# A change to a kernel

A Trainium2 kernel in Tile for eight cores. Each change is traced through the code before it is run; then its result is given, and at the end why.

## The inputs

From the reference program:

~~~python
kernel_name = 'mk_adaln_d1_jaxref_r8_2129ae'
~~~

The reference program's inputs, by name, type and shape, before any split over the cores:

~~~text
L0_attn_x: bfloat16 [32, 256, 128]
L0_attn_conv_w: bfloat16 [4, 1, 128]
L0_attn_conv_b: bfloat16 [128]
L0_attn_Wp: bfloat16 [128, 128]
L0_attn_bp: bfloat16 [128]
L0_attn_Ws: bfloat16 [128, 64]
L0_attn_bs: bfloat16 [64]
L0_attn_A_log: bfloat16 [64]
L0_attn_dt_log: bfloat16 [64]
L0_attn_Wo: bfloat16 [64, 128]
L0_attn_bo: bfloat16 [128]
L0_ffn_Wr: bfloat16 [128, 64]
L0_ffn_br: bfloat16 [64]
L0_ffn_Wup: bfloat16 [64, 128, 32]
L0_ffn_bup: bfloat16 [64, 32]
L0_ffn_Wgate: bfloat16 [64, 128, 32]
L0_ffn_bgate: bfloat16 [64, 32]
L0_ffn_Wdown: bfloat16 [64, 32, 128]
L0_ffn_bdown: bfloat16 [64, 128]
L0_c: bfloat16 [32, 128]
L0_wmod: bfloat16 [128, 768]
~~~

## The kernel

This version passes the check below.

~~~python
from contextlib import ExitStack
import numpy as np
import concourse.bass as bass
from concourse import mybir
from concourse.libnrt import PhysicalAddress
from concourse.replica_groups import get_dma_mask_from_physical, logical_to_physical_core_id
F32 = mybir.dt.float32
BF = mybir.dt.bfloat16
I32 = mybir.dt.int32
AF = mybir.ActivationFunctionType
OP = mybir.AluOpType
AX = mybir.AxisListType
ET = mybir.EngineType
GRID = [-2.2, -1.5, -0.8, -0.5, -0.2, -0.13, -0.075, -0.048,
        -0.015, 0.019, 0.063, 0.2, 0.3, 0.46, 1.0, 1.9]
K = len(GRID)
KV, KP = 9, 1
GROUPS = [list(range(8))]
HALVED = 11
DIRECT = (2, 5, 8, 10)
LAST = ((14, 1), (15, 1))
LNEXP = "natural_log_exp_and_others"
SILU = "silu_and_others"
def input_shard_spec():
    eight = ("core_a", "core_b", "hbm")
    return {"L0_attn_x": (eight, None, None), "L0_c": (eight, None)}
def kernel(tc, ins, outs):
    nc = tc.nc
    V, S, G, T = nc.vector, nc.scalar, nc.gpsimd, nc.tensor
    out = outs[0]
    x = ins["L0_attn_x"]
    with tc.sbuf_pool(name="w", bufs=1) as wp, tc.sbuf_pool(name="rot", bufs=3) as rot, \
            ExitStack() as stack, tc.tile_pool(name="dr", bufs=1, space=bass.MemoryType.DRAM) as dr, \
            tc.manual_schedule(engines={ET.PE, ET.Activation, ET.DVE, ET.Pool, ET.SP}):
        def sb(name, shape, dt=F32):
            return wp.tile(shape, dt, name=name)
        psa = tc.psum_pool(name="psa", bufs=1)
        pools = [psa.__enter__()]
        def bank(name, n=512, dt=F32, tag="a", bufs=7):
            return pools[0].tile([128, n], dt, name=name, tag=tag, bufs=bufs)
        def big(name, x=False):
            if x:
                return pools[2].tile([128, 2, 512], F32, name=name, tag="bigx", bufs=1)
            return pools[1].tile([128, 2, 512], F32, name=name, tag="big", bufs=2)
        def one(name):
            return pools[3].tile([128, 512], F32, name=name, tag="one", bufs=2)
        def small(name, n=512, dt=F32):
            return pools[1].tile([128, n], dt, name=name, tag="sm", bufs=2) if len(pools) > 1 else bank(name, n, dt)
        def row(name):
            return ins[name].rearrange("(o n) -> o n", o=1)
        class Gather:
            def __init__(self, dst):
                self.dst = dst
                self.ctx = tc.collective(replica_groups=GROUPS, shared_outs=[dst], sems=1)
                self.cc = self.ctx.__enter__()
                self.n = 0
            def send(self, dst, src):
                self.cc.remote_dma_broadcast_einops(dst, src, remote_sem=self.cc.sems[0], repeat="R p f -> S p R f")
                self.n += 16
            def wait(self):
                self.cc.wait_inc(self.cc.sems[0], self.n, acquire=[self.dst])
                self.ctx.__exit__(None, None, None)
        y, a = nc.sync, nc.scalar
        rowsA = sb("rowsA", [16, 128], BF)
        V.memset(rowsA[:], 0.0)
        epst = sb("epst", [128, 1])
        V.memset(epst[:], 1e-5)
        xs = sb("xs", [128, 4, 2, 128], BF)
        rowsB = sb("rowsB", [32, 128], BF)
        rowsC = sb("rowsC", [4, 128], BF)
        wmod = sb("wmod", [128, 768], BF)
        wpj = sb("wpj", [128, 2, 64], BF)
        ws = sb("ws", [128, 64], BF)
        wo2 = sb("wo2", [128, 128], BF)
        wr = sb("wr", [128, 64], BF)
        br1 = sb("br1", [1, 64], BF)
        bob = sb("bob", [1, 128], BF)
        bdn = sb("bdn", [128, 128], BF)
        wup = sb("wup", [128, 16, 4, 32], BF)
        wgt = sb("wgt", [128, 16, 4, 32], BF)
        wdn = sb("wdn", [128, 16, 128], BF)
        for half, eng in ((0, y), (1, a)):
            eng.dma_start(out=xs[:, 2 * half:2 * half + 2].rearrange("p b j d -> p b (j d)"),
                          in_=x[2 * half:2 * half + 2].rearrange("b (p j) d -> p b (j d)", j=2))
        a.dma_start(out=rowsC[:], in_=ins["L0_c"][:, :])
        S.preload_act_table_set(LNEXP)
        y.dma_start(out=wmod[:], in_=ins["L0_wmod"][:, :])
        y.dma_start(out=rowsA[0:4, :], in_=ins["L0_attn_conv_w"].rearrange("k o d -> (k o) d"))
        y.dma_start(out=rowsA[4:5, :], in_=row("L0_attn_conv_b"))
        y.dma_start(out=rowsA[5:7, 0:64], in_=ins["L0_attn_bp"].rearrange("(c n) -> c n", c=2))
        y.dma_start(out=rowsA[7:8, 0:64], in_=row("L0_attn_bs"))
        y.dma_start(out=rowsA[8:9, 0:64], in_=row("L0_attn_A_log"))
        y.dma_start(out=rowsA[9:10, 0:64], in_=row("L0_attn_dt_log"))
        y.dma_start(out=wpj[:], in_=ins["L0_attn_Wp"].rearrange("d (c n) -> d c n", c=2))
        y.dma_start(out=ws[:], in_=ins["L0_attn_Ws"][:, :])
        y.dma_start(out=wo2[0:64, :], in_=ins["L0_attn_Wo"][:, :])
        y.dma_start(out=wo2[64:128, :], in_=ins["L0_attn_Wo"][:, :])
        y.dma_start(out=bob[:], in_=row("L0_attn_bo"))
        y.dma_start(out=br1[:], in_=row("L0_ffn_br"))
        y.dma_start(out=wr[:], in_=ins["L0_ffn_Wr"][:, :])
        y.dma_start(out=rowsB[0:16, :].rearrange("g (e h) -> g e h", e=4), in_=ins["L0_ffn_bup"].rearrange("(e g) h -> g e h", e=4))
        y.dma_start(out=rowsB[16:32, :].rearrange("g (e h) -> g e h", e=4), in_=ins["L0_ffn_bgate"].rearrange("(e g) h -> g e h", e=4))
        for e in range(4):
            sl = slice(e * 16, e * 16 + 16)
            y.dma_start(out=wup[:, :, e, :], in_=ins["L0_ffn_Wup"][sl].rearrange("g d h -> d g h"))
            y.dma_start(out=wgt[:, :, e, :], in_=ins["L0_ffn_Wgate"][sl].rearrange("g d h -> d g h"))
        for e in range(4):
            y.dma_start(out=wdn[e * 32:e * 32 + 32], in_=ins["L0_ffn_Wdown"][e * 16:e * 16 + 16].rearrange("g h d -> h g d"))
        for h in range(2):
            y.dma_start(out=bdn[h * 64:h * 64 + 64, :], in_=ins["L0_ffn_bdown"][:, :])
        iot = sb("iot", [128, 128], I32)
        G.iota(iot[:], [[1, 128]], base=128, channel_multiplier=-1)
        ones1 = sb("ones1", [1, 512], BF)
        G.memset(ones1[:], 1.0)
        warm = sb("warm", [128, 512], BF)
        G.memset(warm[:], 0.0)
        hT = sb("hT", [128, 4, 260], BF)
        G.memset(hT[:, :, 0:3], 0.0)
        addc = sb("addc", [128, 24])
        G.memset(addc[:], 0.0)
        G.memset(addc[:, 4:8], 1.0)
        G.memset(addc[:, 12:16], 1.0)
        onesf = sb("onesf", [128, 128])
        G.memset(onesf[:], 1.0)
        identb = sb("identb", [128, 128], BF)
        V.tensor_scalar(identb[:], iot[:], 128.0, None, OP.is_equal)
        m64 = sb("m64", [128, 128], I32)
        V.tensor_single_scalar(m64[:], iot[:], 63, OP.bitwise_and)
        hsum = sb("hsum", [128, 128], F32)
        V.tensor_scalar(hsum[:], m64[:], 0.0, None, OP.is_equal)
        identf = sb("identf", [128, 128], F32)
        V.tensor_scalar(identf[:], iot[:], 128.0, None, OP.is_equal)
        def ln_stats(mv, st, src):
            for i in range(4):
                V.bn_stats(st[:, i, :], src(i))
            for i in range(4):
                V.bn_aggr(mv[:, i, :], st[:, i, :])
        def ln_rs(rs, mv):
            S.activation(rs[:], mv[:, :, 1], AF.Ln, bias=epst[:, 0:1])
            S.activation(rs[:], rs[:], AF.Exp, scale=-0.5)
        def ln_nm(nm, mv, rs):
            V.scalar_tensor_tensor(nm[:], mv[:, :, 0], -1.0, rs[:], OP.mult, OP.mult)
        L = {}
        for n, k in (("a", 8), ("b0", 4), ("b1", 4)):
            L[n] = (sb("mv" + n, [128, k, 2]), sb("st" + n, [128, k, 6]), sb("rs" + n, [128, k]), sb("nm" + n, [128, k]))
        wps = bank("wps", tag="heat", bufs=1)
        def heat(n):
            for i in range(n):
                T.matmul(wps[:], lhsT=warm[:, 0:128], rhs=warm[:], start=True, stop=True)
        def bn(mv, st, src):
            for i in range(4):
                V.bn_stats(st[:, i, :], src(i))
        def aggr(mv, st):
            for i in range(4):
                V.bn_aggr(mv[:, i, :], st[:, i, :])
        mv, st, rs, nm = L["a"]
        heat(5)
        cpc = small("cpc", 4, BF)
        T.transpose(cpc[:, 0:4], rowsC[:], identb[0:4, 0:4])
        cT = sb("cT", [128, 4])
        sil = sb("sil", [128, 4])
        for i in range(8):
            V.bn_stats(st[:, i, :], xs[:, i // 2, i % 2, :])
            if i == 6:
                V.tensor_copy(cT[:], cpc[:, 0:4])
        S.activation(sil[:], cT[:], AF.Exp, scale=-1.0)
        for i in range(8):
            V.bn_aggr(mv[:, i, :], st[:, i, :])
        ln_rs(rs, mv)
        V.tensor_scalar(sil[:], sil[:], 1.0, None, OP.add)
        V.reciprocal(sil[:], sil[:])
        V.tensor_tensor(sil[:], sil[:], cT[:], OP.mult)
        ln_nm(nm, mv, rs)
        wmf = sb("wmf", [128, 768])
        for i in range(3):
            G.tensor_copy(wmf[:, i * 256:i * 256 + 256], wmod[:, i * 256:i * 256 + 256])
        mps = small("mps", 24)
        order = (0, 1, 3, 4, 2, 5)
        def modmm(js):
            for j in js:
                q = order[j]
                T.matmul(mps[:, 4 * j:4 * j + 4], lhsT=wmf[:, q * 128:(q + 1) * 128], rhs=sil[:], start=True, stop=True)
        heat(4)
        modmm((0, 1))
        modc = sb("modc", [128, 24])
        xh = sb("xh", [128, 8, 128], BF)
        ptA = [bank(f"ptA{i}", 512, BF) for i in range(2)]
        def norm(eng, dst, src, rs, nm, i):
            if eng is S:
                S.activation(dst, src, AF.Identity, scale=rs[:, i:i + 1], bias=nm[:, i:i + 1])
            else:
                eng.tensor_scalar(dst, src, rs[:, i:i + 1], nm[:, i:i + 1], OP.mult, OP.add)
        for i in range(8):
            norm((V, S, V, G)[i % 4], xh[:, i, :], xs[:, i // 2, i % 2, :], rs, nm, i)
        V.tensor_tensor(modc[:, 0:8], mps[:, 0:8], addc[:, 0:8], OP.add)
        def tA(i):
            b = i // 2
            T.transpose(ptA[b % 2][:, (b // 2) * 256 + (i % 2) * 128:(b // 2) * 256 + (i % 2) * 128 + 128],
                        xh[:, i, :], identb[:])
        heat(1)
        for i in range(4):
            tA(i)
        heat(1)
        cpa = small("cpa", 16, BF)
        T.transpose(cpa[:, 0:16], rowsA[:], identb[0:16, 0:16])
        for i in range(4, 8):
            tA(i)
        mpg = small("mpg", 16)
        def modmm2(js):
            for j in js:
                T.matmul(mpg[:, 4 * j - 8:4 * j - 4], lhsT=wmf[:, order[j] * 128:(order[j] + 1) * 128], rhs=sil[:], start=True, stop=True)
        modmm2((4, 5))
        cols = sb("cols", [128, 16])
        V.tensor_copy(cols[:], cpa[:, 0:16])
        wpk = sb("wpk", [128, 4, 2, 64], BF)
        cbcol = sb("cbcol", [128, 1], BF)
        for k in (0, 1):
            G.tensor_scalar(wpk[:, k], wpj[:], cols[:, k:k + 1], 0.0, OP.mult, OP.add)
        V.tensor_copy(cbcol[:], cols[:, 4:5])
        for k in (2, 3):
            V.tensor_scalar(wpk[:, k], wpj[:], cols[:, k:k + 1], None, OP.mult)
        for b in range(4):
            src = ptA[b % 2][:, (b // 2) * 256:(b // 2) * 256 + 256].rearrange("d (j p) -> d p j", j=2)
            dst = hT[:, b, 3:259].rearrange("d (p j) -> d p j", j=2)
            if b % 2 == 0:
                S.activation(dst, src, AF.Identity, scale=modc[:, 4 + b:5 + b], bias=modc[:, b:b + 1])
            else:
                V.tensor_scalar(dst, src, modc[:, 4 + b:5 + b], modc[:, b:b + 1], OP.mult, OP.add)
        S.preload_act_table_set("softplus")
        gcl = sb("gcl", [128, 8])
        gtm = sb("gtm", [128, 8])
        pB = [small("pB"), small("pC")]
        pU = small("pU")
        def proj(dst, w, k0, kn):
            for half in range(2):
                for k in range(kn):
                    T.matmul(dst[half * 64:half * 64 + 64], lhsT=w(k),
                             rhs=hT[:, 2 * half:2 * half + 2, k0 + k:k0 + k + 256],
                             start=(k == 0), stop=(k == kn - 1))
        bps = small("bps", 7)
        T.matmul(bps[:, 0:5], lhsT=hsum[:], rhs=cols[:, 5:10], start=True, stop=True)
        for c in range(2):
            for half in range(2):
                T.matmul(bps[half * 64:half * 64 + 64, 5 + c:6 + c], lhsT=wpj[:, c, :], rhs=cbcol[:], start=True, stop=True)
        heat(1)
        proj(pB[0][:], lambda k: wpk[:, k, 0, :], 0, 4)
        proj(pU[:], lambda k: ws[:], 3, 1)
        V.tensor_copy(modc[:, 16:24], mpg[:, 8:16])
        vec = sb("vec", [128, 7])
        V.tensor_copy(vec[:], bps[:, 0:7])
        V.tensor_scalar(gtm[:], modc[:, 16:24], 0.0, 2.0, OP.is_ge, OP.mult)
        V.scalar_tensor_tensor(gcl[:], modc[:, 16:24], -1.0, modc[:, 16:24], OP.mult, OP.max)
        bcv = sb("bcv", [128, 2])
        V.tensor_tensor(bcv[:], vec[:, 5:7], vec[:, 0:2], OP.add)
        V.tensor_scalar(gcl[:], gcl[:], 0.25, None, OP.max)
        V.scalar_tensor_tensor(gcl[:], gtm[:], -1.0, gcl[:], OP.add, OP.mult)
        gbd = dr.tile([4, 128], F32, name="gbd")
        gbr = sb("gbr", [128, 4, 128])
        y.dma_start(out=gbd[:].rearrange("b d -> d b"), in_=gcl[:, 4:8])
        y.dma_start(out=gbr[:], in_=gbd[:].unsqueeze(0).to_broadcast([128, 4, 128]))
        dg = sb("dg", [128, 4, 128])
        for b in range(4):
            (G if b < 2 else V).tensor_scalar(dg[:, b, :], identf[:], gcl[:, b:b + 1], 0.0, OP.mult, OP.add)
        gps = small("gps")
        for b in range(4):
            T.matmul(gps[:, b * 128:(b + 1) * 128], lhsT=onesf[:], rhs=dg[:, b, :], start=True, stop=True)
        proj(pB[1][:], lambda k: wpk[:, k, 1, :], 0, 4)
        modmm2((2, 3))
        spl = sb("spl", [128, 2])
        S.activation(spl[:], vec[:, 3:5], AF.Softplus)
        dec = sb("dec", [128, 1])
        V.tensor_tensor(dec[:], spl[:, 0:1], spl[:, 1:2], OP.mult)
        V.tensor_scalar(dec[:], dec[:], -1.0, 1.0, OP.mult, OP.add)
        d0 = rot.tile([128, 512], F32, name="d0", tag="tA", bufs=9)
        V.tensor_scalar(d0[:], warm[:], dec[:, 0:1], None, OP.add)
        V.memset(d0[:, 256:257], 0.0)
        spB = rot.tile([128, 512], F32, name="spB", tag="tA", bufs=9)
        S.activation(spB[:], pB[0][:], AF.Softplus, bias=bcv[:, 0:1])
        gab = sb("gab", [128, 512])
        S.preload_act_table_set(SILU)
        S.copy(gab[:], gps[:])
        d1 = rot.tile([128, 512], F32, name="d1", tag="tA", bufs=9)
        V.scalar_tensor_tensor(d1[:], pU[:], vec[:, 2:3], spB[:], OP.add, OP.mult)
        stt = rot.tile([128, 512], F32, name="stt", tag="tA", bufs=9)
        V.tensor_tensor_scan(stt[:], d0[:], d1[:], 0.0, OP.mult, OP.add)
        thC = rot.tile([128, 512], F32, name="thC", tag="tA", bufs=9)
        S.activation(thC[:], pB[1][:], AF.Tanh, bias=bcv[:, 1:2])
        S.preload_act_table_set(LNEXP)
        wob = sb("wob", [128, 2, 128], BF)
        for half in range(2):
            hs = slice(half * 64, half * 64 + 64)
            V.scalar_tensor_tensor(wob[hs], wo2[hs, :].unsqueeze(1).to_broadcast([64, 2, 128]), spl[hs, 1:2],
                                   gab[hs, half * 256:half * 256 + 256].rearrange("p (b d) -> p b d", b=2),
                                   OP.mult, OP.mult)
        gbo = sb("gbo", [1, 4, 128], BF)
        G.tensor_tensor(gbo[:], gab[0:1, :].rearrange("p (b d) -> p b d", b=4),
                        bob[:].unsqueeze(1).to_broadcast([1, 4, 128]), OP.mult)
        yT = sb("yT", [128, 512], BF)
        V.tensor_tensor(yT[:], stt[:], thC[:], OP.mult)
        V.tensor_tensor(modc[:, 8:16], mpg[:, 0:8], addc[:, 8:16], OP.add)
        cpb = small("cpb", 32, BF)
        T.transpose(cpb[:, 0:32], rowsB[:], identb[0:32, 0:32])
        bug = sb("bug", [128, 32])
        heat(3)
        pidx = sb("pidx", [128, 1], I32)
        G.iota(pidx[:], [[0, 1]], base=0, channel_multiplier=1)
        jcol = sb("jcol", [128, 1])
        G.tensor_scalar(jcol[:], pidx[:], 64.0, 1.0, OP.is_ge, OP.mult)
        sgn = sb("sgn", [128, 1])
        G.tensor_scalar(sgn[:], jcol[:], 2.0, -1.0, OP.mult, OP.add)
        dcol = sb("dcol", [128, 128])
        G.tensor_scalar(dcol[:], hsum[:], sgn[:, 0:1], 0.0, OP.mult, OP.add)
        eye2 = sb("eye2", [128, 64])
        G.tensor_copy(eye2[:], hsum[:, 0:64])
        hcol = sb("hcol", [128, 2], BF)
        G.memset(hcol[:, 0:1], 1.0)
        G.memset(hcol[:, 1:2], -0.5)
        c256 = sb("c256", [1, 16], BF)
        G.memset(c256[:], 256.0)
        gf = sb("gf", [128, K])
        for i in range(K):
            G.memset(gf[:, i:i + 1], float(np.exp(GRID[i])) / 8.0)
        grid = sb("grid", [128, K + 2])
        G.memset(grid[:, 0:1], 0.0)
        G.memset(grid[:, K + 1:K + 2], 1.0)
        cd = sb("cd", [128, 2 * K + 3])
        G.memset(cd[:, 0:1], 4096.0)
        G.memset(cd[:, K + 1:K + 2], 0.0)
        V.tensor_copy(bug[:], cpb[:, 0:32])
        iota32 = sb("iota32", [128, 32])
        G.iota(iota32[:], [[1, 32]], base=1, channel_multiplier=0, allow_small_or_imprecise_dtypes=True)
        ones64 = sb("ones64", [128, 1], BF)
        G.memset(ones64[:], 1.0)
        pa = [small(f"pa{i}") for i in range(2)]
        x2 = sb("x2", [128, 2, 512])
        for half in range(2):
            T.matmul(pa[half][:], lhsT=ones1[:, 0:128],
                     rhs=gbo[:, 2 * half:2 * half + 2, :].unsqueeze(2).to_broadcast([1, 2, 2, 128]), start=True, stop=False)
        for half in range(2):
            hs = slice(half * 64, half * 64 + 64)
            for i in range(4):
                b, j = 2 * half + i // 2, i % 2
                lhs = yT[hs, (b % 2) * 256:(b % 2) * 256 + 256].rearrange("n (p j) -> n j p", j=2)[:, j, :]
                T.matmul(pa[half][:, i * 128:(i + 1) * 128], lhsT=lhs, rhs=wob[hs, b % 2, :], start=False, stop=(i == 3))
        xh2 = sb("xh2", [128, 8, 128], BF)
        h2T = sb("h2T", [128, 8, 128], BF)
        ptB, lg = {}, {}
        esb = sb("esb", [128, 4, 2, 64])
        psm = sb("psm", [128, 4, 2, 64])
        mx = sb("mx", [128, 2, 4])
        sme = sb("sme", [128, 2, 4])
        def resid(half):
            V.tensor_tensor(x2[:, half, :], pa[half][:], xs[:, 2 * half:2 * half + 2].rearrange("p b j d -> p (b j d)"), OP.add)
        def src2(half):
            return lambda i: x2[:, half, i * 128:(i + 1) * 128]
        def norm2(half):
            mv, st, rs, nm = L[f"b{half}"]
            ln_nm(nm, mv, rs)
            for bb in range(2):
                ptB[half, bb] = small(f"ptB{half}{bb}", 256, BF)
            for i in range(4):
                s = 4 * half + i
                norm((V, S, G, V)[i], xh2[:, s, :], src2(half)(i), rs, nm, i)
                T.transpose(ptB[half, i // 2][:, (i % 2) * 128:(i % 2) * 128 + 128], xh2[:, s, :], identb[:])
        def mod2(half, bb):
            b = 2 * half + bb
            dst = h2T[:, 2 * b:2 * b + 2, :].rearrange("d j p -> d (j p)")
            src = ptB[half, bb][:]
            if bb == 1 and half == 0:
                S.activation(dst, src, AF.Identity, scale=modc[:, 12 + b:13 + b], bias=modc[:, 8 + b:9 + b])
            else:
                V.tensor_scalar(dst, src, modc[:, 12 + b:13 + b], modc[:, 8 + b:9 + b], OP.mult, OP.add)
        def bias(half):
            lg[half] = small(f"lg{half}", 256)
            T.matmul(lg[half][:], lhsT=ones1[:, 0:128], rhs=br1[:].unsqueeze(1).to_broadcast([1, 4, 64]), start=True, stop=False)
        def logits(half):
            for i in range(4):
                T.matmul(lg[half][:, i * 64:(i + 1) * 64], lhsT=h2T[:, 4 * half + i, :], rhs=wr[:], start=False, stop=(i == 3))
        def maxes(half):
            V.tensor_reduce(mx[:, half], lg[half][:].rearrange("p (k e) -> p k e", k=4), AX.X, OP.max, negate=True)
        def exps(half):
            for i in range(4):
                S.activation(esb[:, i, half, :], lg[half][:, i * 64:(i + 1) * 64], AF.Exp, bias=mx[:, half, i:i + 1],
                             accum_out=sme[:, half, i:i + 1])
        def softmax(half):
            if half:
                V.reciprocal(sme[:, half], sme[:, half])
            V.tensor_tensor(psm[:, :, half, :], esb[:, :, half, :],
                            sme[:, half].unsqueeze(2).to_broadcast([128, 4, 64]), OP.mult)
        hh = sb("hh", [128, 16, 1024], BF)
        sua = {}
        h2f = h2T[:].rearrange("d s p -> d (s p)")
        acts = []
        for i in range(HALVED):
            acts += [[(k, i, t) for t in range(2)] for k in ("s" if i in DIRECT else "sp")]
        for t in range(2):
            acts += [[(k, i, t) for k in "sp"] for i in range(HALVED, 16) if (i, t) not in LAST]
        acts.append([("s",) + u for u in LAST])
        dves = [(i, t) for i in DIRECT for t in range(2)] + list(LAST)
        apend, vpend, filling, gts = [], [], [], {}
        def fill(units, x=False):
            if units is not None:
                filling.append((units, big("p" + units[0][0] + str(units[0][1]), x), [0, 1], x))
            units, p, todo, x = filling[0]
            n = todo.pop(0)
            k, i, t = units[n]
            T.matmul(p[:, n], lhsT=(wup if k == "s" else wgt)[:, i].rearrange("d e h -> d (e h)"),
                     rhs=h2f[:, t * 512:(t + 1) * 512], start=True, stop=True)
            if not todo:
                filling.pop(0)
                apend.append((units, p, x))
        def v_mm():
            i, t = dves.pop(0)
            p = one(f"pv{i}{t}")
            T.matmul(p[:], lhsT=wgt[:, i].rearrange("d e h -> d (e h)"), rhs=h2f[:, t * 512:(t + 1) * 512],
                     start=True, stop=True)
            vpend.append((i, t, p))
        def act(k, i, sl, src):
            t0, n = sl.start, sl.stop - sl.start
            if k == "s":
                p = rot.tile([128, 1024], BF, name=f"su{i}", tag="su", bufs=10) if n == 1024 else \
                    rot.tile([128, 512], BF, name=f"su{i}", tag="mkV", bufs=6)
                S.activation(p[:], src, AF.Silu, bias=bug[:, i:i + 1])
                put = sua
            else:
                p = rot.tile([128, 1024], BF, name="gt", bufs=4) if n == 1024 else \
                    rot.tile([128, 512], BF, name="gt", tag="mkS", bufs=6)
                S.activation(p[:], src, AF.Identity, bias=bug[:, 16 + i:17 + i])
                put = gts
            for t in range(2):
                if t0 <= t * 512 < sl.stop:
                    put[i, t] = p[:, t * 512 - t0:t * 512 - t0 + 512]
            if n == 1024:
                put[i] = p[:]
        def cut(ts):
            return slice(ts[0] * 512, ts[-1] * 512 + 512)
        def a_ev():
            units, p, x = apend.pop(0)
            if units[0][:2] == units[1][:2]:
                act(units[0][0], units[0][1], cut((0, 1)), p[:].rearrange("p t n -> p (t n)"))
            else:
                for n, (k, i, t) in enumerate(units):
                    act(k, i, cut((t,)), p[:, n])
            return units, x
        def v_ev():
            i, t, p = vpend.pop(0)
            V.scalar_tensor_tensor(hh[:, i, cut((t,))], p[:], bug[:, 16 + i:17 + i], sua[i, t], OP.add, OP.mult)
        def p_mul(eng, i, ts):
            key = i if len(ts) == 2 else (i, ts[0])
            eng.tensor_tensor(hh[:, i, cut(ts)], gts[key], sua[key], OP.mult)
        DA, DV, DH, DP, LAT = 1.0, 0.667, 0.605, 2.08, 0.1
        INF = 1e9
        now = {"A": 0.0, "V": 0.0, "G": 0.0, "T": 0.0}
        lim = {"A": -INF, "V": -INF, "G": -INF, "T": -INF}
        dpe, vfrom = [0.43], [INF]
        afill, vfill, vslot, slots = [], [], [], [(0.0, False), (0.0, False), (0.0, True)]
        sdone, gdone, gtt, hdone = {}, {}, {}, {}
        hleft, dleft, fxt = [], [], {}
        left, hms, accs = {0: 16, 1: 16, 2: 16}, {}, {}
        hooks, closing, ddone, obt = [], [], {}, {}
        def run(**limits):
            lim.update(limits)
            while True:
                cand = []
                def offer(t, prio, e, dur, c, x=None):
                    t = max(t, now[e])
                    if t + (dur if e in "VG" else 0.0) < lim[e]:
                        cand.append((t, prio, e, dur, c, x))
                if apend:
                    offer(afill[0] + LAT, 0, "A", DA if apend[0][0][0][:2] == apend[0][0][1][:2] else 1.14, "A")
                if vpend:
                    offer(max(vfill[0], sdone[vpend[0][:2]]) + LAT, 0.3, "V", DV, "V")
                if gtt:
                    i = min(gtt)
                    n = 0.5 * len(i[1])
                    if i[0] < 13 and now["V"] < INF:
                        offer(gtt[i] + LAT, 0, "G", DP * n, "P", i)
                    late = [i for i in gtt if i[0] >= 13]
                    for i in late:
                        offer(gtt[i] + LAT, 0.6 if i[1] == (1,) else 0.2 + 0.001 * i[0], "V", DH * 0.5 * len(i[1]) + 0.03, "Q", i)
                    i = max(gtt)
                    if not late and now["V"] + DH < max(now["G"], gtt[i]) + DP and (len(gtt) > 1 or now["G"] > now["V"] + 0.5):
                        offer(gtt[i] + LAT, 0.2, "V", DH + 0.03, "Q", i)
                if now["T"] >= vfrom[0] and any(x for t, x in slots):
                    t = [t for t, x in slots if x][0]
                    slots.remove((t, True))
                    psx.__exit__(None, None, None)
                    pools.append(stack.enter_context(tc.psum_pool(name="psy", bufs=2, reuse_waits="tile")))
                    vslot.extend([t, t])
                    vfrom[0] = INF
                if dves and vslot and dves[0] in sdone:
                    offer(max(vslot[0], sdone[dves[0]] - 0.5) + LAT, 0, "T", dpe[0], "v")
                if filling:
                    offer(now["T"], 0, "T", dpe[0], "f")
                elif slots and acts:
                    offer(min(slots)[0] + LAT, 1, "T", dpe[0], "f", acts)
                rd = [(max(gdone[2 * q, h], gdone[2 * q + 1, h], fxt[h, q // 2] - LAT) + LAT, h, q) for h, q in hleft
                      if (2 * q, h) in gdone and (2 * q + 1, h) in gdone]
                if rd:
                    t, h, q = min(rd, key=lambda r: (max(r[0], now["V"]), r[1], r[2]))
                    offer(t, 0.4 + 0.4 * h, "V", DH, "H", (h, q, V))
                    if not any(i[0] < 13 for i in gtt):
                        t, h, q = max(rd, key=lambda r: (-max(r[0], now["G"]), r[1], r[2]))
                        if max(t, now["G"]) + DP < now["V"] + (len(hleft) - 1) * DH + 0.3 * len(gtt) + (0.0 if 0 in obt else 0.54):
                            offer(t, 2, "G", DP, "H", (h, q, G))
                dd = [(hdone[min(x[0], 1), x[1]] + LAT, x) for x in dleft if (min(x[0], 1), x[1]) in hdone
                      and (x[0] < 2 or not dves and not vpend)]
                if dd:
                    t, x = min(dd, key=lambda r: (max(r[0], now["T"]), r[1]))
                    dur = dpe[0] if x[0] == 0 else dpe[0] / 2 + 0.01
                    if (acts or filling) and slots and max(t, now["T"]) + dur > min(slots)[0] + LAT + 0.1:
                        t = max(t, min(slots)[0] + LAT)
                    offer(t, 2, "T", dur, "D", x)
                for f, _ in closing:
                    f(offer)
                if not cand:
                    return
                t, _, e, dur, c, x = min(cand, key=lambda r: r[:2])
                end = now[e] = t + dur
                if c == "A":
                    units, sx = a_ev()
                    afill.pop(0)
                    slots.append((end, sx))
                    for n, (k, i, u) in enumerate(units):
                        at = end if n or units[0][:2] == units[1][:2] else t + 0.57
                        if k == "s":
                            sdone[i, u] = at
                        else:
                            gtt[i, (0, 1) if units[0][:2] == units[1][:2] else (u,)] = at
                elif c == "V":
                    u = vpend[0][:2]
                    v_ev()
                    vfill.pop(0)
                    vslot.append(end)
                    gdone[u] = end
                elif c == "v":
                    v_mm()
                    vslot.pop(0)
                    vfill.append(end)
                elif c in "PQ":
                    p_mul(G if c == "P" else V, *x)
                    del gtt[x]
                    for u in x[1]:
                        gdone[x[0], u] = end
                elif c == "f":
                    if x is not None:
                        slots.sort()
                        fill(x.pop(0), slots.pop(0)[1])
                    else:
                        fill(None)
                        afill.append(end)
                elif c == "H":
                    hm(*x)
                    hleft.remove(x[:2])
                    hdone[x[:2]] = end
                elif c == "D":
                    down(*x)
                    dleft.remove(x)
                    ddone[x[0]] = end
                else:
                    closing[0][1](c, x, end)
                for f in list(hooks):
                    if f():
                        hooks.remove(f)
        def busy(e, t, dur):
            now[e] = max(now[e], t) + dur
        ev1 = sb("ev1", [128, 8, 1])
        ex1 = Gather(ev1[:])
        (mv0, st0, rs0, nm0), (mv1, st1, rs1, nm1) = L["b0"], L["b1"]
        resid(0)
        bn(mv0, st0, src2(0))
        aggr(mv0, st0)
        ln_rs(rs0, mv0)
        resid(1)
        heat(4)
        bias(0)
        norm2(0)
        bn(mv1, st1, src2(1))
        mod2(0, 1)
        mod2(0, 0)
        aggr(mv1, st1)
        ln_rs(rs1, mv1)
        logits(0)
        heat(2)
        bias(1)
        maxes(0)
        norm2(1)
        exps(0)
        mod2(1, 0)
        mod2(1, 1)
        logits(1)
        m8 = sb("m8", [128, 2, 8])
        pz = sb("pz", [128, 64])
        V.max(m8[:, 0, :], esb[:, 0, 0, :])
        V.match_replace(pz[:], m8[:, 0, :], esb[:, 0, 0, :], -1.0)
        maxes(1)
        exps(1)
        V.reciprocal(sme[:, 0], sme[:, 0])
        V.max(m8[:, 1, :], pz[:])
        p16 = sb("p16", [128, 1])
        V.tensor_tensor(p16[:], m8[:, 1, 7:8], sme[:, 0, 0:1], OP.mult)
        q1 = small("q1", 1)
        T.matmul(q1[:], lhsT=onesf[:], rhs=p16[:], start=True, stop=True)
        softmax(0)
        vl = sb("vl", [128, 1])
        V.tensor_scalar(vl[:], q1[:], 1.0 / 128.0, None, OP.mult)
        ex1.send(ev1[:], vl[:])
        ex1.wait()
        S.preload_act_table_set(SILU)
        softmax(1)
        psa.__exit__(None, None, None)
        pools.append(stack.enter_context(tc.psum_pool(name="psb", bufs=2, reuse_waits="tile")))
        psx = tc.psum_pool(name="psx", bufs=1, reuse_waits="tile")
        pools.append(psx.__enter__())
        vb = sb("vb", [128, 1])
        V.tensor_reduce(vb[:], ev1[:].rearrange("p r f -> p (r f)"), AX.X, OP.add)
        V.tensor_scalar(grid[:, 1:K + 1], gf[:], vb[:, 0:1], 0.9999999, OP.mult, OP.min)
        ev2 = sb("ev2", [128, 8, K])
        ex2 = Gather(ev2[:])
        now.update(A=29.2, V=29.9, G=30.2, T=24.3)
        run(T=26.7)
        cl = small("cl")
        src = psm[:].rearrange("p k h e -> p (k h e)")
        kinds = [V] * KV + [G] * KP + [S] * (K - KV - KP)
        for i in sorted(range(K), key=lambda i: (0.4 * i if kinds[i] is V else 1.4 * (i - KV + 1) if kinds[i] is G else 0.62 * (i - KV - KP + 1))):
            eng = kinds[i]
            mk = rot.tile([128, 4, 128], BF, name="mk" + ("S" if eng is S else "V"), tag="mk" + ("S" if eng is S else "V"), bufs=6)
            dst = mk[:].rearrange("p k m -> p (k m)")
            if eng is S:
                S.activation(dst, src, AF.Sign, bias=grid[:, i + 1:i + 2], scale=-1.0)
            else:
                eng.tensor_scalar(dst, src, grid[:, i + 1:i + 2], 1.0, OP.is_ge, OP.mult)
            for k in range(4):
                T.matmul(cl[:, i:i + 1], lhsT=mk[:, k, :], rhs=hcol[:, 1:2] if eng is S else hcol[:, 0:1],
                         start=(k == 0), stop=(k == 3 and eng is not S))
            if eng is S:
                T.matmul(cl[:, i:i + 1], lhsT=ones1[:, 0:128], rhs=c256[:, 0:1], start=False, stop=True)
        cls = sb("cls", [128, K])
        V.tensor_copy(cls[:], cl[:, 0:K])
        ex2.send(ev2[:], cls[:])
        ex2.wait()
        now["T"] = 29.78
        pp = small("pp", 512)
        for k in range(4):
            T.transpose(pp[:, k * 128:(k + 1) * 128], psm[:, k].rearrange("p h e -> p (h e)"), identf[:])
        now["T"] = 30.64
        P = sb("P", [128, 512])
        ptot = sb("ptot", [128, 1])
        V.tensor_scalar(P[:], pp[:], 1.0, None, OP.mult, OP.add, accum_out=ptot[:])
        N1 = K + 1
        dvg = sb("dvg", [128, N1])
        V.tensor_tensor(dvg[:], grid[:, 1:N1 + 1], grid[:, 0:N1], OP.subtract)
        run(A=33.4, T=31.9, G=35.1)
        csx = cd[:, 0:K + 2]
        V.tensor_reduce(csx[:, 1:K + 1], ev2[:].rearrange("p r f -> p f r"), AX.X, OP.add)
        V.scalar_tensor_tensor(cd[:, K + 2:2 * K + 3], csx[:, 0:N1], 2.0 ** -11, csx[:, 1:N1 + 1], OP.add, OP.subtract)
        q3 = small("q3", 4 * N1 + 2)
        T.matmul(q3[:, 0:2 * N1 + 1], lhsT=onesf[:], rhs=cd[:], start=True, stop=True)
        T.matmul(q3[:, 2 * N1 + 1:4 * N1 + 2], lhsT=hsum[:], rhs=cd[:], start=True, stop=True)
        ctv, dct = q3[:, 0:N1], q3[:, N1 + 1:2 * N1 + 1]
        cev, dce = q3[:, 2 * N1 + 1:3 * N1 + 1], q3[:, 3 * N1 + 2:4 * N1 + 2]
        ev3 = sb("ev3", [128, 8, 2, 10])
        ex3 = Gather(ev3[:])
        now["T"] = 33.0
        run(A=35.2, T=35.3, G=37.3)
        dpe[0] = 0.22
        rct = sb("rct", [128, N1])
        V.reciprocal(rct[:], dct)
        ft = sb("ft", [128, N1])
        V.scalar_tensor_tensor(ft[:], ctv, -131072.0, rct[:], OP.add, OP.mult)
        rce = sb("rce", [128, N1])
        V.reciprocal(rce[:], dce)
        V.tensor_scalar(ft[:], ft[:], 0.0, 1.0, OP.max, OP.min)
        cv = sb("cv", [128, 1])
        V.scalar_tensor_tensor(ft[:], ft[:], 1.0, dce, OP.mult, OP.mult, accum_out=cv[:])
        k0 = sb("k0", [128, 1])
        V.tensor_scalar(k0[:], cv[:], -1.0 / 64.0, 127.5 + 8388608.0, OP.mult, OP.add)
        V.tensor_scalar(k0[:], k0[:], 8388608.0, 64.0, OP.subtract, OP.mult)
        ca = sb("ca", [128, N1])
        V.tensor_scalar(ca[:], cev, k0[:, 0:1], None, OP.subtract)
        fu = sb("fu", [128, 2, N1])
        V.scalar_tensor_tensor(fu[:, 0, :], ca[:], 16.0, rce[:], OP.add, OP.mult)
        V.scalar_tensor_tensor(fu[:, 1, :], ca[:], -48.0, rce[:], OP.add, OP.mult)
        V.tensor_scalar(fu[:], fu[:], 0.0, 1.0, OP.max, OP.min)
        u2 = sb("u2", [128, 2])
        for j in range(2):
            V.scalar_tensor_tensor(fu[:, j, :], fu[:, j, :], 1.0, dvg[:], OP.mult, OP.mult, accum_out=u2[:, j:j + 1])
        q5 = small("q5", 1)
        T.matmul(q5[:], lhsT=onesf[:], rhs=k0[:], start=True, stop=True)
        now["A"] = 37.0
        now["T"] = 35.8
        ls = sb("ls", [128, 2, 10])
        for j in range(2):
            mk = rot.tile([128, 512], F32, name="mk", bufs=2)
            V.scalar_tensor_tensor(mk[:], P[:], u2[:, j:j + 1], P[:], OP.is_lt, OP.mult, accum_out=ls[:, j, 9:10])
            V.max(ls[:, j, 0:8], mk[:])
            scr = rot.tile([128, 512], BF, name="scrA", bufs=2)
            S.activation(scr[:], P[:], AF.Sign, bias=u2[:, j:j + 1], scale=-1.0, accum_out=ls[:, j, 8:9])
            V.tensor_tensor(ls[:, j, 9:10], ptot[:], ls[:, j, 9:10], OP.subtract)
        for j in range(2):
            for h in range(2):
                ex3.send(ev3[j * 64:j * 64 + 64, :, h, :], ls[h * 64:h * 64 + 64, j, :])
        ex3.wait()
        sumF = sb("sumF", [128, 1])
        V.tensor_scalar(sumF[:], q5[:], 1.0 / 128.0, None, OP.mult)
        kj = sb("kj", [128, 1])
        V.scalar_tensor_tensor(kj[:], jcol[:], 64.0, k0[:], OP.mult, OP.add)
        now["V"] = 38.6
        busy("G", 39.0, 0.2)
        run(A=42.8, T=42.3, G=45.1, V=39.5)
        ev3f = ev3[:].rearrange("p r h f -> p (r h) f")
        srt = sb("srt", [128, 32])
        cand = sb("cand", [128, 16, 8])
        V.max(srt[:, 0:8], ev3f[:, :, 0:8])
        V.match_replace(cand[:], srt[:, 0:8], ev3f[:, :, 0:8], -1.0)
        agg = sb("agg", [128, 2])
        V.tensor_reduce(agg[:], ev3f[:, :, 8:10].rearrange("p a f -> p f a"), AX.X, OP.add)
        V.max(srt[:, 8:16], cand[:])
        cu = sb("cu", [128, 1])
        V.tensor_scalar(cu[:], agg[:, 0:1], -0.5, 4096.0, OP.mult, OP.add)
        V.match_replace(cand[:], srt[:, 8:16], cand[:], -1.0)
        rr = sb("rr", [128, 1])
        V.tensor_tensor(rr[:], kj[:], cu[:], OP.subtract)
        spre = agg[:, 1:2]
        V.max(srt[:, 16:24], cand[:])
        V.tensor_scalar(rr[:], rr[:], 0.0, 32.0, OP.max, OP.min)
        dpre = sb("dpre", [128, 64])
        V.tensor_scalar(dpre[:], dcol[:, 0:64], spre, None, OP.mult)
        V.match_replace(cand[:], srt[:, 16:24], cand[:], -1.0)
        rz = sb("rz", [128, 1])
        V.tensor_scalar(rz[:], rr[:], 0.5, 2.0, OP.is_lt, OP.mult)
        V.max(srt[:, 24:32], cand[:])
        junk = sb("junk", [128, 32])
        sl32 = sb("sl32", [128, 1])
        V.scalar_tensor_tensor(junk[:], iota32[:], rr[:, 0:1], srt[:], OP.is_le, OP.mult, accum_out=sl32[:])
        junk2 = sb("junk2", [128, 32])
        tht = sb("tht", [128, 1])
        V.scalar_tensor_tensor(junk2[:], iota32[:], rr[:, 0:1], srt[:], OP.is_equal, OP.mult, accum_out=tht[:])
        sd = sb("sd", [128, 64])
        V.scalar_tensor_tensor(sd[:], dcol[:, 0:64], sl32[:, 0:1], dpre[:], OP.mult, OP.add)
        q6 = small("q6", 64)
        vfrom[0] = 43.2
        T.matmul(q6[:], lhsT=onesf[:], rhs=sd[:], start=True, stop=True)
        V.scalar_tensor_tensor(tht[:], tht[:], 1.0 - 2.0 ** -22, rz[:], OP.mult, OP.add)
        th2 = sb("th2", [128, 2])
        V.tensor_tensor(th2[:, 1:2], tht[:], jcol[:], OP.mult)
        V.tensor_tensor(th2[:, 0:1], tht[:], th2[:, 1:2], OP.subtract)
        now["T"] = 42.9
        run(A=43.0, T=43.0)
        q7 = small("q7", 2)
        T.matmul(q7[:], lhsT=hsum[:], rhs=th2[:], start=True, stop=True)
        now["T"] = 43.25
        run(A=45.0, T=44.95)
        gj = sb("gj", [128, 64])
        ng = sb("ng", [128, 1])
        gcol = sb("gcol", [128, 1])
        V.scalar_tensor_tensor(gj[:], q6[:], 1.0, eye2[:], OP.mult, OP.mult, accum_out=gcol[:])
        V.tensor_scalar(gj[:], q6[:], gcol[:, 0:1], None, OP.is_gt, OP.add, accum_out=ng[:])
        tq = sb("tq", [128, 2])
        V.tensor_copy(tq[:], q7[:, 0:2])
        V.tensor_tensor(tq[:, 1:2], tq[:, 1:2], tq[:, 0:1], OP.subtract)
        se = sb("se", [128, 1])
        V.tensor_scalar(se[:], ng[:], sumF[:, 0:1], 2048.0, OP.add, OP.is_lt)
        th = sb("th", [128, 1])
        V.scalar_tensor_tensor(th[:], se[:], tq[:, 1:2], tq[:, 0:1], OP.mult, OP.add)
        fsT = sb("fsT", [128, 512], BF)
        V.scalar_tensor_tensor(fsT[:], P[:], th[:, 0:1], P[:], OP.is_ge, OP.mult)
        fsd = dr.tile([128, 512], BF, name="fsd")
        fxa = sb("fxa", [128, 2, 16, 512], BF)
        y.dma_start(out=fsd[:], in_=fsT[:])
        for g in range(4):
            y.dma_start(out=fxa[:, 0, g, :], in_=fsT[g:49 + g:16, :].unsqueeze(1).to_broadcast([4, 32, 512]))
        for h in range(2):
            for q in range(1 - h, 4):
                sl = slice(4 * q, 4 * q + 4)
                y.dma_start(out=fxa[:, h, sl, :],
                            in_=fsd[h * 64:h * 64 + 64].rearrange("(e g) t -> e g t", e=4)[:, sl].rearrange("e g t -> e (g t)")
                            .unsqueeze(1).to_broadcast([4, 32, 2048]))
        rinv = sb("rinv", [128, 8])
        full = sb("full", [128, 4, 8, 256], BF)
        tail = tc.collective(replica_groups=GROUPS, shared_outs=[full[:]], sems=4)
        tcc = tail.__enter__()
        def phys(arm, rank):
            return logical_to_physical_core_id(arm.logical - arm.logical % 8 + rank, arm.node_id_4)
        def to_rank0(bs):
            for arm in tc.SwitchCoreId([ET.Pool, ET.SP]):
                masks = [get_dma_mask_from_physical(phys(arm, r), phys(arm, 0)) for r in range(8)]
                rank = arm.logical % 8
                to = PhysicalAddress.from_phys(phys(arm, 0), node_id=arm.node_id_4)
                if rank == 0 and bs[0] == 0:
                    tcc.wait_entry_barrier(synchronizes=[full[:]])
                for b in bs:
                    src = ob[b][:]
                    if rank:
                        tcc.remote_dma(full[:, b, rank], src, remote_sem=tcc.sems[b], pid=to.pnc, routing_id=to.rid,
                                       dma_engine_mask=masks[rank])
                    else:
                        y.dma_start(out=ov[:, 0, b], in_=src)
                for b in bs if rank == 0 else ():
                    tcc.wait_inc(tcc.sems[b], sum(bin(m).count("1") for m in masks[1:]), acquire=[full[:, b]])
                    y.dma_start(out=ov[:, 1:8, b], in_=full[:, b, 1:8])
        ov = out.rearrange("(r b) (p j) d -> p r b (j d)", b=4, j=2)
        def hm(h, q, eng):
            hms[h, q] = rot.tile([128, 2, 512], BF, name="hm", tag="tA", bufs=9)
            eng.tensor_tensor(hms[h, q][:], hh[:, 2 * q:2 * q + 2, h * 512:(h + 1) * 512], fxa[:, h, 2 * q:2 * q + 2, :], OP.mult)
        parts = [(0, slice(0, 512)), (1, slice(0, 256)), (1, slice(256, 512))]
        def tiles(p):
            h, cs = parts[p]
            return [(k, slice(cs.start + k, cs.start + k + 128)) for k in range(0, cs.stop - cs.start, 128)]
        def down_bias(p):
            h, cs = parts[p]
            hs = slice(h * 64, h * 64 + 64)
            n = cs.stop - cs.start
            accs[p] = (one("acc2") if p == 2 else small(f"acc{p}"))[:, 0:n]
            T.matmul(accs[p], lhsT=warm[0:1, 0:128], rhs=warm[0:1, 0:n], start=True, stop=False)
            for k, ts in tiles(p):
                T.matmul(accs[p][:, k:k + 128], lhsT=fsT[hs, ts], rhs=bdn[hs, :], start=False, stop=False)
        def down(p, q, t):
            h, cs = parts[p]
            if p not in accs:
                down_bias(p)
            left[p] -= 1
            for k, ts in tiles(p):
                T.matmul(accs[p][:, k:k + 128], lhsT=hms[h, q][:, t, ts], rhs=wdn[:, 2 * q + t, :], start=False,
                         stop=left[p] == 0 and ts.stop == cs.stop)
        def rows(h):
            hs = slice(h * 64, h * 64 + 64)
            rsp = pools[1].tile([128, 4], F32, name=f"rsp{h}", tag="sm", bufs=2)
            for k in range(4):
                T.matmul(rsp[:, k:k + 1], lhsT=fsT[hs, k * 128:k * 128 + 128], rhs=ones64[hs, :], start=True, stop=True)
            V.tensor_scalar(rinv[:, 4 * h:4 * h + 4], rsp[:, 0:4], 1e-6, None, OP.add)
        sent = set()
        ob = [sb(f"ob{b}", [128, 256], BF) for b in range(4)]
        def finish_b(b):
            p = max(b - 1, 0)
            tmp = gab[:, (b % 2) * 256:(b % 2) * 256 + 256]
            for k in range(2):
                i, c = 2 * b + k, (256 * b if p == 0 else 0) + 128 * k
                V.scalar_tensor_tensor(tmp[:, k * 128:k * 128 + 128], accs[p][:, c:c + 128], rinv[:, i:i + 1], gbr[:, b, :],
                                       OP.mult, OP.mult)
            (G if b < 2 else V).tensor_tensor(ob[b][:], tmp, x2[:, b // 2, (b % 2) * 256:(b % 2) * 256 + 256], OP.add)
        def finishers(offer):
            for b in range(4):
                p = max(b - 1, 0)
                if left[p] == 0 and b not in obt:
                    offer(ddone[p] + 0.2, 0.35, "V", 0.54 if b < 2 else 0.87, "O", b)
                if b < 2 and b in obt and b not in sent and (b == 0 or 0 in sent):
                    offer(obt[b] + LAT, 3, "G", 0.7, "X", (b,))
            if 2 in obt and 3 in obt and 1 in sent and 2 not in sent:
                offer(max(obt[2], obt[3]) + LAT, 3, "G", 1.2, "X", (2, 3))
        def finish(c, x, end):
            if c == "O":
                finish_b(x)
                obt[x] = end
                if x < 2:
                    busy("G", end + LAT, 0.7)
                    obt[x] = now["G"]
            else:
                to_rank0(x)
                sent.update(x)
        closing.append((finishers, finish))
        def prep():
            if min(now["V"], now["T"]) < 46.0:
                return False
            rows(0)
            rows(1)
            V.reciprocal(rinv[:], rinv[:])
            busy("T", 0.0, 0.1)
            busy("V", 0.0, 0.4)
            return True
        def biases():
            if now["T"] < 47.6:
                return False
            down_bias(0)
            down_bias(1)
            busy("T", 0.0, 0.4)
            return True
        hleft += [(h, q) for h in range(2) for q in range(8)]
        dleft += [(p, q, t) for p in range(3) for q in range(8) for t in range(2)]
        fxt.update({(h, c): 50.2 + 1.59 * (4 * h + c) for h in range(2) for c in range(4)})
        hooks += [prep, biases]
        dpe[0] = 0.263
        now["V"] = 45.0
        run(A=INF, T=INF, V=INF, G=INF)
        assert not hooks
        tail.__exit__(None, None, None)
~~~

## The check

Each version is built for the chip and then run in the instruction-level simulator with its race detector on. The run must end, and the outputs must be finite and agree with the reference within bounds. A version can fail by a data race, a semaphore race, a deadlock, NaN or inf, wrong values, a read of memory that it has not written, or a refusal by the build. The simulator fills memory that was never written with NaN and refuses most reads of bytes that still belong to an earlier tile. Tile gives a tile its slot at its first write; tiles of one tag take their slots in the order in which the code first writes them, while other ready work may be reordered; a deadlock over slots is found when the kernel is built.

## Change 1, to the kernel above

~~~diff
--- before.py
+++ after.py
@@ -823,27 +823,29 @@
             for k, ts in tiles(p):
                 T.matmul(accs[p][:, k:k + 128], lhsT=hms[h, q][:, t, ts], rhs=wdn[:, 2 * q + t, :], start=False,
                          stop=left[p] == 0 and ts.stop == cs.stop)
-        def rows(h):
-            hs = slice(h * 64, h * 64 + 64)
-            rsp = pools[1].tile([128, 4], F32, name=f"rsp{h}", tag="sm", bufs=2)
-            for k in range(4):
-                T.matmul(rsp[:, k:k + 1], lhsT=fsT[hs, k * 128:k * 128 + 128], rhs=ones64[hs, :], start=True, stop=True)
-            V.tensor_scalar(rinv[:, 4 * h:4 * h + 4], rsp[:, 0:4], 1e-6, None, OP.add)
+        def rows():
+            rsp = small("rsp", 8)
+            for h in range(2):
+                for k in range(4):
+                    T.matmul(rsp[:, 4 * h + k:4 * h + k + 1], lhsT=fsT[h * 64:h * 64 + 64, k * 128:k * 128 + 128],
+                             rhs=ones64[h * 64:h * 64 + 64, :], start=True, stop=True)
+            V.tensor_scalar(rinv[:], rsp[:, 0:8], 1e-6, None, OP.add)
+            V.reciprocal(rinv[:], rinv[:])
         sent = set()
         ob = [sb(f"ob{b}", [128, 256], BF) for b in range(4)]
         def finish_b(b):
             p = max(b - 1, 0)
-            tmp = gab[:, (b % 2) * 256:(b % 2) * 256 + 256]
+            tmp = (gab if b < 2 else P)[:, (b % 2) * 256:(b % 2) * 256 + 256]
             for k in range(2):
                 i, c = 2 * b + k, (256 * b if p == 0 else 0) + 128 * k
                 V.scalar_tensor_tensor(tmp[:, k * 128:k * 128 + 128], accs[p][:, c:c + 128], rinv[:, i:i + 1], gbr[:, b, :],
                                        OP.mult, OP.mult)
-            (G if b < 2 else V).tensor_tensor(ob[b][:], tmp, x2[:, b // 2, (b % 2) * 256:(b % 2) * 256 + 256], OP.add)
+            (G if b == 1 else V).tensor_tensor(ob[b][:], tmp, x2[:, b // 2, (b % 2) * 256:(b % 2) * 256 + 256], OP.add)
         def finishers(offer):
             for b in range(4):
                 p = max(b - 1, 0)
                 if left[p] == 0 and b not in obt:
-                    offer(ddone[p] + 0.2, 0.35, "V", 0.54 if b < 2 else 0.87, "O", b)
+                    offer(ddone[p] + 0.2, 0.35, "V", 0.54 if b == 1 else 0.87, "O", b)
                 if b < 2 and b in obt and b not in sent and (b == 0 or 0 in sent):
                     offer(obt[b] + LAT, 3, "G", 0.7, "X", (b,))
             if 2 in obt and 3 in obt and 1 in sent and 2 not in sent:
@@ -852,7 +854,7 @@
             if c == "O":
                 finish_b(x)
                 obt[x] = end
-                if x < 2:
+                if x == 1:
                     busy("G", end + LAT, 0.7)
                     obt[x] = now["G"]
             else:
@@ -860,25 +862,23 @@
                 sent.update(x)
         closing.append((finishers, finish))
         def prep():
-            if min(now["V"], now["T"]) < 46.0:
+            if now["T"] < 45.1:
                 return False
-            rows(0)
-            rows(1)
-            V.reciprocal(rinv[:], rinv[:])
-            busy("T", 0.0, 0.1)
-            busy("V", 0.0, 0.4)
+            rows()
+            down_bias(0)
+            busy("T", 0.0, 0.55)
+            busy("V", 0.0, 0.35)
             return True
-        def biases():
-            if now["T"] < 47.6:
+        def bias1():
+            if now["T"] < 51.8:
                 return False
-            down_bias(0)
             down_bias(1)
-            busy("T", 0.0, 0.4)
+            busy("T", 0.0, 0.45)
             return True
         hleft += [(h, q) for h in range(2) for q in range(8)]
         dleft += [(p, q, t) for p in range(3) for q in range(8) for t in range(2)]
         fxt.update({(h, c): 50.2 + 1.59 * (4 * h + c) for h in range(2) for c in range(4)})
-        hooks += [prep, biases]
+        hooks += [prep, bias1]
         dpe[0] = 0.263
         now["V"] = 45.0
         run(A=INF, T=INF, V=INF, G=INF)
~~~

### Trace

1. Diff in order.
 - `rows(h)` becomes `rows()`. One PSUM tile `rsp` of [128, 8] under tag "sm" replaces `rsp0` and `rsp1`; the reciprocal of `rinv` moves inside.
 - `finish_b`: scratch for b = 2, 3 moves from `gab` to `P`; the final add runs on G only for b == 1.
 - `finishers` and `finish`: cost estimates and the `busy("G", ...)` follow that engine choice.
 - `prep`: fires at `now["T"]` of 45.1, without the V test, and calls `rows()` and `down_bias(0)`.
 - `biases` becomes `bias1`, threshold 51.8, only `down_bias(1)`. The hook list follows.

2. Slots of tag "sm" (bufs=2, in `pools[1]`). `small` takes `pools[1]` since `len(pools) > 1`. First writes run cl 0, pp 1, q3 0, q5 1, q6 0, q7 1, then rsp 0, acc0 1, acc1 0. Does each old tile finish before its successor's first write in the code? q6 is last read by `V.tensor_scalar(gj[:], q6[:], ...)` and q7 by `V.tensor_copy(tq[:], q7[:, 0:2])`. Both stand before the last `run`. rsp is last read by the `V.tensor_scalar(rinv[:], rsp[:, 0:8], ...)` inside `rows()`, before any acc1 write as long as `prep` precedes `bias1`. The thresholds 45.1 and 51.8 and the list order `[prep, bias1]` give that. No slot cycle.

3. Could `down(1, ...)` create acc1 before `bias1`, so that `down_bias(1)` runs twice and discards partial sums? `down` for p = 1 needs `hdone[(1, q)]`, and `hm(1, q)` waits for `fxt[1, q // 2]`, at least 50.2 + 1.59 * 4 = 56.56. Before that the T queue carries the remaining fills. `acts` holds 18 + 8 + 1 = 27 entries, at about 1.0 each on A; roughly half are done by 45, so fills continue well past 51.8. The first such event with T at 51.8 or more fires the hook, and hooks are tried after every event. One creation only. For p = 0, `prep` fires at the first T events after 45.1, while `hm(0, 0)` cannot start before 50.2. acc0 is also created once, and `assert not hooks` holds.

4. Are the inputs of the earlier `prep` written? `fsT`, `bdn`, `warm` and `ones64` are all produced in lines before the last `run`; `fsT` comes from `V.scalar_tensor_tensor(fsT[:], P[:], th[:, 0:1], ...)`. PE waits for that V instruction, and V's work up to it depends only on PE work emitted earlier. V's wait on rsp points backward too. Removing the V time test alters the scheduling estimate, not a dependence.

5. Values in `rows()`. For h = 0, k = 0..3 the columns are 0..3; for h = 1 they are 4..7. All eight are written, and `rinv[:]` is [128, 8], matching `rsp[:, 0:8]`. `finish_b` uses `i = 2 * b + k`, 0..7: b = 2, k = 0 takes column 4, the first of half 1. Each matmul has start=True, so bits are cleared over the bank, but data stays and nothing accumulates across columns.

6. Now PE positions for those eight matmuls. For h = 0, `lhsT=fsT[h * 64:h * 64 + 64, ...]` is partitions 0 to 63: K = 64, row tile 0. For h = 1 it is partitions 64 to 127: K = 64, row tile 64. Both have M = 128, so both write all four quadrants of one bank. Formerly `rsp0` and `rsp1` took different "sm" slots, hence different banks. Now h = 0, k = 3 (column 3) is followed directly on PE by h = 1, k = 0 (column 4) in the same bank. Does anything separate them? The Trainium skill (PSUM) states that different row tiles cannot access one bank at the same time, that hardware does not restrict it, and that two such writes of one tiling mode in one bank × quadrant collide, with silently wrong sums at one or two columns. Each matmul here writes one column.

7. Does PE queue order close it? The TensorE page says matmuls on different row groups run concurrently, starting about 4 ns apart; completing in program order does not prevent overlapping writes. Tile gives two PE instructions queue order only, and that is not enough across row tiles of one tile's bank. No V or other-engine dependence lies between column 3 and column 4, since both only wait on the same `fsT`. The suspicion stands.

8. A comparison: `down_bias(1)` puts a K = 1 matmul of `warm[0:1, ...]` at row 0 before K = 64 matmuls at row 64 in one bank. Those have different row heights, thus different tiling modes, while the measured collision is for one mode. In `pa`, each half's K = 64 matmuls go to their own bank. So the printed code elsewhere keeps equal-height row tiles in separate banks, and `rows()` is the first place that mixes them.

9. Scratch in `P`: [128, 512] F32, sliced 0:256 for b = 2 and 256:512 for b = 3. The readers of `P` (mask ops, `S.activation(scr...)`, `fsT`) are all emitted earlier, and Tile tracks the write after read. `gab` is still used for b = 0 and 1, in disjoint halves. V's add of `tmp` and `x2` has both inputs in SBUF from partition 0, which is legal.

10. The sends: `obt[0]` is now V's end time. `to_rank0((0,))` is emitted after `finish_b(0)`, and `src = ob[b][:]` is a tracked read. No semaphore count changes.

11. Weighing: slots, hooks, scratch and engine choice all close. What remains is the shared `rsp` bank written by row tiles 0 and 64 back to back with nothing between them, present on every schedule. Forecast: a PSUM bank conflict between the h = 0 and h = 1 matmuls, reported as a race. The remaining doubt is whether the detector counts single-column writes of this kind.

Verdict before the run: it fails with a data race (chance of passing: 23 in 100).

### Result

The version failed with a data race.

~~~text
concourse.bass_interp.WorkerRaceCondition: Worker process crashed during simulation: 1 (exit code 1), 2 (exit code 1), 3 (exit code 1), 4 (exit code 1), 5 (exit code 1), 6 (exit code 1), 7 (exit code 1), 8 (exit code 1)
Worker 1 raised bass_rust.PsumBankConflict: PSUM bank conflict (core 0): PE WRITE(rsp_876) and the earlier PE WRITE(rsp_876) both use PSUM bank 4, partitions 0-31, and nothing orders them: the earlier instruction is PE instruction #399 and engine PE is only synchronized with PE instructions through #381. PSUM collision: two Tensor Engine matmuls from different row tiles (stationary operands at SBUF partitions 0 and 64, tiling mode 64x128) write the same PSUM bank quadrant (partitions 0-127 and 0-127) without ordering. The PE array runs different row tiles of one tiling mode concurrently; on tr [cut]
Prior Instruction I-880 :  PE Matmult out=[dt.float32@rsp_876_set+3:[[8, 128], [1, 1]]] in=[dt.bfloat16@ones64_410_set:[[1, 64], [1, 1]], dt.bfloat16@fsT_846_set+384:[[512, 64], [1, 128]]] start_tensor_calc=True stop_tensor_calc=True tile_size=(64, 128) tile_position=(0, 0) ldweights=False  layer=timed_kernel
Current Instruction I-881 :  PE Matmult out=[dt.float32@rsp_876_set+4:[[8, 128], [1, 1]]] in=[dt.bfloat16@ones64_410_set+64:[[1, 64], [1, 1]], dt.bfloat16@fsT_846_set+32768:[[512, 64], [1, 128]]] start_tensor_calc=True stop_tensor_calc=True tile_size=(64, 128) tile_position=(64, 0) ldweights=False  layer=timed_kernel
Prior Instruction Traceback:
File "kernel.py", line 884, in kernel
run(A=INF, T=INF, V=INF, G=INF)
File "kernel.py", line 563, in run
if f():
File "kernel.py", line 867, in prep
rows()
File "kernel.py", line 830, in rows
T.matmul(rsp[:, 4 * h + k:4 * h + k + 1], lhsT=fsT[h * 6
~~~

## Trying a fix

Steps 6 and 7 found this fault. Instructions I-880 (`rsp` column 3, `fsT` partitions 0-63) and I-881 (column 4, partitions 64-127) are its column 3 and 4 pair, in bank 4. A repair must remove the second row tile, or the shared bank; masked full-height sums keep one bank.

~~~diff
--- before.py
+++ after.py
@@ -330,6 +330,7 @@
         iota32 = sb("iota32", [128, 32])
         G.iota(iota32[:], [[1, 32]], base=1, channel_multiplier=0, allow_small_or_imprecise_dtypes=True)
-        ones64 = sb("ones64", [128, 1], BF)
-        G.memset(ones64[:], 1.0)
+        ones64 = sb("ones64", [128, 2], BF)
+        G.tensor_scalar(ones64[:, 0:1], jcol[:], -1.0, 1.0, OP.mult, OP.add)
+        G.tensor_copy(ones64[:, 1:2], jcol[:])
         pa = [small(f"pa{i}") for i in range(2)]
         x2 = sb("x2", [128, 2, 512])
@@ -828,6 +829,6 @@
             for h in range(2):
                 for k in range(4):
-                    T.matmul(rsp[:, 4 * h + k:4 * h + k + 1], lhsT=fsT[h * 64:h * 64 + 64, k * 128:k * 128 + 128],
-                             rhs=ones64[h * 64:h * 64 + 64, :], start=True, stop=True)
+                    T.matmul(rsp[:, 4 * h + k:4 * h + k + 1], lhsT=fsT[:, k * 128:k * 128 + 128],
+                             rhs=ones64[:, h:h + 1], start=True, stop=True)
             V.tensor_scalar(rinv[:], rsp[:, 0:8], 1e-6, None, OP.add)
             V.reciprocal(rinv[:], rinv[:])
~~~

All eight matmuls now contract over 128 partitions from partition 0, so `rsp` has only one row tile. `jcol` is 0 below partition 64 and 1 above, so the two columns of `ones64` select the halves exactly in bf16, and `fsT` is finite and fully written. The slot order of step 2 is unchanged. A second fault behind the first, in the accumulators or the new scratch, remains possible but no printed line suggests one. Chance of passing: 88 in 100.

The patched version passed the check.

The run confirms that `rsp` can keep one bank once each of its eight matmuls contracts from partition 0; the version was not run on a chip. This is a cure and adds no wait between the eight matmuls. It gives up only the possible overlap of the two row tiles and keeps the whole change. "A repair must remove the second row tile, or the shared bank" is too strict: a real wait between columns 3 and 4 would also order the writes.

## Why change 1 failed

The deciding rule is in the message and in the Trainium skill's PSUM page: two row tiles of one tiling mode may not write one bank and quadrant unordered, and queue order on PE does not separate them. Before the change, `rsp0` and `rsp1` were two live tiles of tag "sm" with `bufs=2`, hence two banks. The same page gives, measured on trn2, error 1004 at four or more columns and silently wrong sums at one or two, so a chip would likely give wrong row sums here (not run).

The trace in hindsight. The forecast was right, and steps 6 and 7 decided it; both hold. The result settles the doubt of step 11: the detector does count single-column writes.

Recounted: tag "sm" alternates from cl at slot 0 to rsp at 0, acc0 at 1, acc1 at 0; `acts` has 18 + 8 + 1 = 27 entries; 50.2 + 1.59 * 4 = 56.56.

Step 3's "roughly half are done by 45" is an estimate, not a count, and the firing of `bias1` while fills continue rests on it. The repair leaves the hooks untouched, and the patched version passed.

When a change merges small PSUM tiles into one, check the partition start and height of each matmul's stationary operand: equal-height row tiles of one tiling mode at different starts need outputs in separate banks or separate quadrants, a wait or an explicit drain between them, or to become one row tile, as with one full-height contraction.
